# A change to a kernel

A Trainium2 kernel in Tile for eight cores. Each change is traced through the code before it is run; then its result is given, and at the end why.

## The inputs

From the reference program:

~~~python
kernel_name = 'mk_recurrent_d1_jaxref_r4_aa4fe6'
_drawn_inputs = setup_float32
def setup_float32(seed: int=0):
    np.random.seed(seed)
    _w = jnp.asarray
    def _L0_attn_setup():
        import jax, jax.numpy as jnp
        import numpy as np
        D_MODEL = 512
        N_HEADS = 16
        SEQ_LEN = 512
        BATCH = 2
        BIAS_MAX = 8.0
        def alibi_bias(n_heads, seq_len, dtype):
            pos = jnp.arange(1 - seq_len, 1, dtype=dtype)
            m = jnp.arange(1, n_heads + 1, dtype=dtype) * (BIAS_MAX / n_heads)
            slopes = 1.0 / 2.0 ** m
            return pos[None, :] * slopes[:, None]
        key = jax.random.key(0)
        k1, k2, k3 = jax.random.split(key, 3)
        s = 1.0 / np.sqrt(D_MODEL)
        x = jax.random.normal(k1, (BATCH, SEQ_LEN, D_MODEL), dtype=jnp.float32)
        Wqkv = jax.random.normal(k2, (3 * D_MODEL, D_MODEL), dtype=jnp.float32) * s
        b_qkv = jnp.zeros((3 * D_MODEL,), dtype=jnp.float32)
        Wout = jax.random.normal(k3, (D_MODEL, D_MODEL), dtype=jnp.float32) * s
        b_out = jnp.zeros((D_MODEL,), dtype=jnp.float32)
        return {'x': x, 'Wqkv': Wqkv, 'b_qkv': b_qkv, 'Wout': Wout, 'b_out': b_out}
    _L0_attn_in = _L0_attn_setup()
    def _L0_ffn_setup():
        import jax, jax.numpy as jnp
        import numpy as np
        DIM = 512
        HIDDEN = 2048
        NUM_EXPERTS = 2
        BATCH, SEQ = (4, 256)
        key = jax.random.key(0)
        k1, k2, k3, k4 = jax.random.split(key, 4)
        x = jax.random.normal(k1, (BATCH, SEQ, DIM), dtype=jnp.float32)
        w_router = jax.random.normal(k2, (NUM_EXPERTS, DIM), dtype=jnp.float32) * (1.0 / np.sqrt(DIM))
        w_fc = jax.random.normal(k3, (NUM_EXPERTS, HIDDEN, DIM), dtype=jnp.float32) * (1.0 / np.sqrt(DIM))
        w_proj = jax.random.normal(k4, (NUM_EXPERTS, DIM, HIDDEN), dtype=jnp.float32) * (1.0 / np.sqrt(HIDDEN))
        return {'x': x, 'w_router': w_router, 'w_fc': w_fc, 'w_proj': w_proj}
    _L0_ffn_in = _L0_ffn_setup()
    _d = {'L0_attn_x': _L0_attn_in['x'], 'L0_attn_Wqkv': _L0_attn_in['Wqkv'], 'L0_attn_b_qkv': _L0_attn_in['b_qkv'], 'L0_attn_Wout': _L0_attn_in['Wout'], 'L0_attn_b_out': _L0_attn_in['b_out'], 'L0_ffn_w_router': _L0_ffn_in['w_router'], 'L0_ffn_w_fc': _L0_ffn_in['w_fc'], 'L0_ffn_w_proj': _L0_ffn_in['w_proj']}
    _x0 = _d['L0_attn_x']
    _d['L0_attn_x'] = jax.random.normal(jax.random.fold_in(jax.random.key(0), 1), (8, 512, 512), dtype=_x0.dtype)
    del _x0
    return _d
def setup_float32(seed=0):
    import zlib
    import numpy as np
    out = dict(_drawn_inputs(seed))
    spreads = {'L0_attn_b_qkv': (0.0, 0.1), 'L0_attn_b_out': (0.0, 0.1)}
    factors = {}
    for name, (base, spread) in spreads.items():
        noise = np.random.default_rng([zlib.crc32(name.encode()), seed]).standard_normal(out[name].shape)
        drawn = base * np.exp(spread * noise) if base else spread * noise
        out[name] = jnp.asarray(drawn.astype(out[name].dtype))
    for name, factor in factors.items():
        out[name] = (out[name] * factor).astype(out[name].dtype)
    return out
def setup_inputs():
    return {k: jnp.asarray(v).astype(jnp.bfloat16) for k, v in setup_float32(0).items()}
~~~

## The kernel

This version passes the check below.

~~~python
import numpy as np
import concourse.bass as bass
from concourse import mybir
from concourse.kernels.custom_comms.operand import get_peer_info
from concourse.libnrt import PhysicalAddress
from concourse.replica_groups import logical_to_physical_core_id
BF = mybir.dt.bfloat16
F32 = mybir.dt.float32
F16 = mybir.dt.float16
I32 = mybir.dt.int32
ACT = mybir.ActivationFunctionType
ALU = mybir.AluOpType
AX = mybir.AxisListType
ET = mybir.EngineType
H = 16
NS = 576
def input_shard_spec():
    return {"L0_attn_x": (("core_a", "core_b", "hbm"), None, None)}
def _qwidth(h):
    return 128 if h < 2 else 256 if h < 5 else 512
def _exp_pieces():
    cols, table = {}, []
    for h in range(H):
        slope = 2.0 ** (-(h + 1) * 0.5)
        R = _qwidth(h)
        for kt in range(4):
            for a in range(0, 512, R):
                if a + R <= 128 * kt:
                    continue
                cols[h, kt, a] = len(table)
                k = 128 * kt + np.arange(128)
                table.append(slope * (k - (a + R / 2)))
    return cols, np.stack(table, 1).astype(np.float32)
EXP = {0: 0, 1: 0, 3: 1, 4: 1}
SLOT = {0: 0, 1: 128, 3: 320, 4: 448}
TBLK = {0: [0, 4], 1: [0, 1, 4, 3], 2: [0, 1, 4, 3], 3: [1, 3, 2]}
def kernel(tc, ins, outs):
    nc = tc.nc
    x, wqkv, bqkv = ins["L0_attn_x"], ins["L0_attn_Wqkv"], ins["L0_attn_b_qkv"]
    wout, bout = ins["L0_attn_Wout"], ins["L0_attn_b_out"]
    wr, wfc, wproj = ins["L0_ffn_w_router"], ins["L0_ffn_w_fc"], ins["L0_ffn_w_proj"]
    out = outs[0]
    V, S, G, PE = nc.vector, nc.scalar, nc.gpsimd, nc.tensor
    ecols, etab = _exp_pieces()
    NE = etab.shape[1]
    p = np.arange(128)
    tok = p[:, None] + 128 * np.arange(4)[None, :]
    blk = np.stack([p, 128 + p, 256 + p % 64, 320 + p, 448 + p], 1)
    thr = np.tile(64.0 * np.arange(9)[None, :], (128, 1))
    slopes = np.tile((2.0 ** (-0.5 * np.arange(1, 17)))[None, :], (128, 1))
    f32c = np.concatenate([etab, 575.0 - tok, blk, thr, slopes, np.tile(tok, (1, 4))], 1).astype(np.float32)
    f16c = np.concatenate([np.eye(128), (p[:, None] < p[None, :])], 1).astype(np.float16)
    f32d = nc.inline_tensor(f32c, name="f32c")
    f16d = nc.inline_tensor(f16c, name="f16c")
    from contextlib import ExitStack
    with ExitStack() as st:
        cst = st.enter_context(tc.sbuf_pool(name="cst", bufs=1))
        wrk = st.enter_context(tc.sbuf_pool(name="wrk", bufs=2))
        psum = st.enter_context(tc.psum_pool(name="psum", bufs=1))
        def ps(tag, bufs, dtype=F32, shape=(128, 512)):
            return psum.tile(list(shape), dtype, name=tag, tag=tag, bufs=bufs)
        x_sb = cst.tile([128, 4, 512], BF, name="x_sb")
        for t in range(4):
            (nc.sync if t % 2 == 0 else S).dma_start(out=x_sb[:, t, :], in_=x[0, t * 128 : (t + 1) * 128, :])
        fc = cst.tile([128, f32c.shape[1]], F32, name="fc")
        hc = cst.tile([128, f16c.shape[1]], F16, name="hc")
        bqk = cst.tile([8, 128], BF, name="bqk")
        wr2 = cst.tile([2, 512], BF, name="wr2")
        brow = cst.tile([1, 1024], BF, name="brow")
        idb = cst.tile([128, 128], BF, name="idb")
        pm = cst.tile([2, 128], BF, name="pm")
        ones16 = cst.tile([128, 128], F16, name="ones16")
        onesb = cst.tile([128, 128], BF, name="onesb")
        zrow = cst.tile([128, 512], BF, name="zrow")
        sched = tc.manual_schedule(engines={ET.PE, ET.Pool, ET.SP})
        sched.__enter__()
        G.dma_start(out=wr2[:], in_=wr[:, :])
        G.dma_start(out=bqk[:], in_=bqkv[0:1024].rearrange("(t p) -> t p", p=128))
        G.memset(pm[:], 1.0)
        G.affine_select(out=pm[:], in_=pm[:], pattern=[[0, 128]], compare_op=ALU.is_ge, fill=-1.0, base=0, channel_multiplier=-1)
        G.memset(idb[:], 1.0)
        G.affine_select(out=idb[:], in_=idb[:], pattern=[[1, 128]], compare_op=ALU.is_equal, fill=0.0, base=0, channel_multiplier=-1)
        G.dma_start(out=brow[:, 0:512], in_=bqkv[1024:1536].unsqueeze(0))
        G.dma_start(out=hc[:], in_=f16d[:, :])
        G.dma_start(out=fc[:], in_=f32d[:, :])
        G.dma_start(out=brow[:, 512:1024], in_=bout[:].unsqueeze(0))
        G.memset(onesb[:], 1.0)
        G.memset(ones16[:], 1.0)
        G.memset(zrow[:], 0.0)
        zrow4 = cst.tile([128, 512], BF, name="zrow4")
        G.memset(zrow4[:], 0.0)
        keep = cst.tile([128, 1], F32, name="keep")
        G.memset(keep[:], 1.0)
        ebias = fc[:, 0:NE]
        c575 = fc[:, NE : NE + 4]
        cblk = fc[:, NE + 4 : NE + 9]
        cthr = fc[:, NE + 9 : NE + 18]
        cslope = fc[:, NE + 18 : NE + 34]
        cqpos = fc[:, NE + 34 : NE + 50]
        id16 = hc[:, 0:128]
        tri16 = hc[:, 128:256]
        epst = cst.tile([128, 1], F32, name="epst")
        V.memset(epst[:], 1e-5)
        warm = cst.tile([128, 512], BF, name="warm")
        V.memset(warm[:], 0.0)
        wact = cst.tile([128, 1], F32, name="wact")
        S.activation(out=wact[:], in_=epst[:], func=ACT.Sqrt)
        woT = cst.tile([128, 4, 512], BF, name="woT")
        wfT = cst.tile([128, 2 * 4 * 2048], BF, name="wfT")
        wpT = cst.tile([128, 2 * 16 * 512], BF, name="wpT")
        xs = cst.tile([128, 4, NS], BF, name="xs")
        qT_all = cst.tile([128, 2048], BF, name="qT")
        kT_all = cst.tile([128, 2048], BF, name="kT")
        qT = [qT_all[:, g * 512 : g * 512 + 512] for g in range(4)]
        kT = [kT_all[:, g * 512 : g * 512 + 512] for g in range(4)]
        v_sb = cst.tile([128, 4, 512], BF, name="v_sb")
        s_sb = cst.tile([128, 4, 512], BF, name="s_sb")
        ctxT_all = cst.tile([128, 2048], BF, name="ctxT")
        ctxT = [ctxT_all[:, g * 512 : g * 512 + 512] for g in range(4)]
        pp_all = cst.tile([128, 5 * 512], BF, name="pp_all")
        ppT = [pp_all[:, b * 512 : b * 512 + 512] for b in range(5)]
        hw = cst.tile([128, 4], F32, name="hw")
        early = late = cst
        dpool = st.enter_context(tc.tile_pool(name="dram", bufs=1, space=bass.MemoryType.DRAM))
        xs_d = dpool.tile([NS, 512], BF, name="xs_d")
        y_d = dpool.tile([NS, 512], BF, name="y_d")
        r0 = cst.tile([128, 4096], BF, name="r0", tag="r0")
        r1 = cst.tile([128, 4096], BF, name="r1", tag="r1")
        wqT = [v.rearrange("p (k n) -> p k n", k=4) for v in (r0[:, 0:2048], r0[:, 2048:4096], r1[:, 0:2048])]
        xnTa = r1[:, 2048:4096].rearrange("p (k n) -> p k n", k=4)
        for i, a, b in ((0, 128, 256), (1, 128, 256), (2, 0, 512), (0, 256, 512), (1, 256, 512), (0, 0, 128), (1, 0, 128)):
            nc.sync.dma_start_transpose(out=wqT[i][:, :, a:b], in_=wqkv[i * 512 + a : i * 512 + b, :])
        wf4 = wfT[:].rearrange("p (e k n) -> p e k n", e=2, k=4)
        wp4 = wpT[:].rearrange("p (e j n) -> p e j n", e=2, j=16)
        wf8 = wfT[:].rearrange("p (e n) -> p e n", n=2048)
        def load_fc(e):
            for q in range(4):
                r = slice(q * 512, q * 512 + 512)
                nc.sync.dma_start_transpose(out=wf4[:, e, :, r], in_=wfc[e, r, :])
        def load_proj(e, qs=(0, 1, 2, 3)):
            for q in qs:
                r = slice(q * 512, q * 512 + 512)
                nc.sync.dma_start_transpose(out=wp4[:, e, q * 4 : q * 4 + 4, :], in_=wproj[e, :, r])
        load_fc(0)
        xn = early.tile([128, 4, 512], BF, name="xn")
        mv = early.tile([128, 4, 2], F32, name="mv")
        rstd = early.tile([128, 4], F32, name="rstd")
        for i in range(9):
            w = ps("av", 2)
            PE.matmul(w[:], lhsT=warm[:, 0:128], rhs=warm[:], start=True, stop=True)
        wdp = ps("s", 4)
        PE.matmul(wdp[:], lhsT=pm[:], rhs=wr2[:], start=True, stop=True)
        wd = wdp[:]
        bvb = cst.tile([128, 512], BF, name="bvb")
        bob = cst.tile([128, 512], BF, name="bob")
        bqkT = cst.tile([128, 8], F32, name="bqkT")
        def bn(t):
            st6 = wrk.tile([128, 6], F32, name="st6")
            V.bn_stats(out=st6[:], in_=x_sb[:, t, :])
            V.bn_aggr(out=mv[:, t, :], in_=st6[:])
            S.activation(out=rstd[:, t : t + 1], in_=mv[:, t, 1:2], func=ACT.Sqrt, bias=epst[:])
        m3 = early.tile([128, 2], F32, name="m3")
        ms3 = early.tile([128, 2], F32, name="ms3")
        def sum3():
            junk = wrk.tile([128, 512], BF, name="lr")
            S.activation(out=junk[:], in_=x_sb[:, 3, :], func=ACT.Copy, accum_out=m3[:, 0:1])
        def square3():
            S.activation(out=ms3[:, 0:1], in_=m3[:, 0:1], func=ACT.Copy, scale=-1.0 / 512)
            junk = wrk.tile([128, 512], BF, name="lr")
            S.activation(out=junk[:], in_=x_sb[:, 3, :], func=ACT.Square, bias=ms3[:, 0:1], accum_out=ms3[:, 1:2])
            S.activation(out=rstd[:, 3:4], in_=ms3[:, 1:2], func=ACT.Sqrt, scale=1.0 / 512, bias=epst[:])
        def center(t):
            return (mv[:, t, 0:1], ALU.subtract) if t < 3 else (ms3[:, 0:1], ALU.add)
        tps = {}
        def router(t):
            junk = wrk.tile([128, 512], F32, name="th")
            V.scalar_tensor_tensor(
                out=junk[:], in0=x_sb[:, t, :], scalar=center(t)[0], in1=wd[:], op0=center(t)[1], op1=ALU.mult,
                accum_out=dl[:, t : t + 1],
            )
        def norm(t):
            V.reciprocal(out=rstd[:, t : t + 1], in_=rstd[:, t : t + 1])
            V.tensor_scalar(
                out=xn[:, t, :], in0=x_sb[:, t, :], scalar1=center(t)[0], scalar2=rstd[:, t : t + 1],
                op0=center(t)[1], op1=ALU.mult,
            )
            tps[t] = tp = ps("hp", 2, BF) if t < 2 else ps("s", 4, BF)
            for k in range(4):
                PE.transpose(tp[:, k * 128 : (k + 1) * 128], xn[:, t, k * 128 : (k + 1) * 128], idb[:])
            for i in range((2, 1, 0, 0)[t]):
                w = ps("av", 2)
                PE.matmul(w[:], lhsT=warm[:, 0:128], rhs=warm[:], start=True, stop=True)
            if t == 1:
                bps = ps("av", 2, BF)
                PE.transpose(bps[:, 0:8], bqk[:], idb[0:8, 0:8])
                bb = ps("av", 2)
                PE.matmul(bb[:], lhsT=onesb[0:1, :], rhs=brow[:, 0:512], start=True, stop=True)
                biases.extend((bps, bb))
        biases = []
        def tcopy(t):
            src, dst = tps[t][:].rearrange("p (k q) -> p k q", k=4), xnTa[:, :, t * 128 : (t + 1) * 128]
            S.copy(out=dst, in_=src)
        dl = early.tile([128, 4], F32, name="dl")
        e0 = early.tile([128, 4], F16, name="e0")
        ne0 = early.tile([128, 4], F32, name="ne0")
        sc = early.tile([128, 5], F32, name="sc")
        sci = early.tile([128, 5], I32, name="sci")
        eoi = cst.tile([128, 10], I32, name="eoi")
        sc16 = early.tile([128, 4], F16, name="sc16")
        dn = early.tile([128, 2], F32, name="dn")
        dfirst = tc.manual_schedule(engines={ET.DVE})
        dfirst.__enter__()
        with tc.manual_schedule(engines={ET.Activation}):
            bn(0)
            sum3()
            bn(1)
            square3()
            norm(0)
            bn(2)
            tcopy(0)
            norm(1)
            tcopy(1)
            norm(2)
            tcopy(2)
            norm(3)
            tcopy(3)
            V.tensor_copy(out=bqkT[:], in_=biases[0][:, 0:8])
            for t in range(4):
                router(t)
            S.preload_act_table_set("natural_log_exp_and_others")
            S.copy(out=bvb[:], in_=biases[1][:])
            V.tensor_tensor(out=dl[:], in0=dl[:], in1=rstd[:], op=ALU.mult)
            V.tensor_scalar(out=e0[:], in0=dl[:], scalar1=0.0, scalar2=None, op0=ALU.is_ge)
            V.tensor_scalar(out=ne0[:], in0=dl[:], scalar1=0.0, scalar2=None, op0=ALU.is_lt)
            V.tensor_tensor(out=sc[:, 0:4], in0=ne0[:], in1=c575, op=ALU.mult)
        def val(t):
            a = ps("av", 2)
            for k in range(4):
                PE.matmul(a[:], lhsT=xnTa[:, k, t * 128 : (t + 1) * 128], rhs=wqT[2][:, k, :], start=k == 0, stop=k == 3)
            V.tensor_tensor(out=v_sb[:, t, :], in0=a[:], in1=bvb[:], op=ALU.add)
        def qk(g, parts=(0, 1)):
            for which in parts:
                dst = (qT, kT)[which]
                a = ps("hp", 2)
                o = g * 128
                for k in range(4):
                    PE.matmul(a[:], lhsT=wqT[which][:, k, o : o + 128], rhs=xnTa[:, k, :], start=k == 0, stop=k == 3)
                bc = bqkT[:, which * 4 + g : which * 4 + g + 1]
                if g == 1:
                    S.activation(out=dst[g], in_=a[:], func=ACT.Identity, bias=bc)
                else:
                    V.tensor_scalar(out=dst[g], in0=a[:], scalar1=bc, scalar2=None, op0=ALU.add)
        def reload():
            nc.sync.dma_start(out=wfT[:, 0:8192], in_=wfT[:, bass.ds(emid * 8192, 8192)])
            nc.sync.dma_start(out=wpT[:, 0:8192], in_=wpT[:, bass.ds(emid * 8192, 8192)])
        scale = 32.0 ** -0.5
        fsum = cst.tile([128, 10], F32, name="fsum")
        pts = {}
        later = []
        def do_later(n):
            for f, c in later[:n]:
                f(c)
            del later[:n]
        def scores(g, kt):
            q0 = 128 * kt
            pt = late.tile([128, 4, 512 - q0], BF, name=f"pt{kt}", bufs=2)
            sps = [ps("s", 4) for i in range(4)]
            for i in range(4):
                r = slice(32 * i, 32 * i + 32)
                PE.matmul(sps[i][:, q0:512], lhsT=kT[g][r, q0 : q0 + 128], rhs=qT[g][r, q0:512], start=True, stop=True)
            for i in range(4):
                h = 4 * g + i
                R = _qwidth(h)
                for a in range(0, 512, R):
                    lo, hi = max(a, q0), a + R
                    if hi <= lo:
                        continue
                    c = ecols[h, kt, a]
                    S.activation(
                        out=pt[:, i, lo - q0 : hi - q0], in_=sps[i][:, lo:hi], func=ACT.Exp, bias=ebias[:, c : c + 1], scale=scale
                    )
            G.affine_select(
                out=pt[:, :, 0:128], in_=pt[:, :, 0:128], pattern=[[0, 4], [1, 128]], compare_op=ALU.is_ge, fill=0.0,
                base=0, channel_multiplier=-1,
            )
            pts[g, kt] = pt
        def av(g):
            dp = ps("s", 4) if g == 3 else ps("av", 2)
            cp = ps("av", 2)
            for kt in range(4):
                for i in range(4):
                    r = slice(32 * i, 32 * i + 32)
                    PE.matmul(dp[r, 128 * kt : 512], lhsT=onesb[:, 0:32], rhs=pts[g, kt][:, i, :], start=kt == 0, stop=kt == 3, tile_position=(0, 32 * i))
            for kt in range(4):
                for i in range(4):
                    h = 4 * g + i
                    r = slice(32 * i, 32 * i + 32)
                    PE.matmul(cp[r, 128 * kt : 512], lhsT=v_sb[:, kt, h * 32 : h * 32 + 32], rhs=pts[g, kt][:, i, :], start=kt == 0, stop=kt == 3, tile_position=(0, 32 * i))
            dsb = wrk.tile([128, 512], F32, name="dsb")
            if g:
                S.activation(out=dsb[:], in_=dp[:], func=ACT.Ln)
                rd = wrk.tile([128, 512], F32, name="csb")
                S.activation(out=rd[:], in_=dsb[:], func=ACT.Exp, scale=-1.0, accum_out=fsum[:, g : g + 1])
                def check(c):
                    junk = wrk.tile([128, 512], BF, name="u")
                    V.tensor_scalar(
                        out=junk[:], in0=dsb[:], scalar1=43.0, scalar2=0.0, op0=ALU.is_lt, op1=ALU.add, accum_out=fsum[:, 4 + g : 5 + g]
                    )
                def divide(c):
                    V.tensor_tensor(out=ctxT[g], in0=cp[:], in1=rd[:], op=ALU.mult)
                later.extend([(check, 0), (divide, 0)])
                return
            csb = wrk.tile([128, 512], F32, name="csb")
            S.activation(out=dsb[:], in_=dp[:], func=ACT.Copy, accum_out=fsum[:, g : g + 1])
            S.copy(out=csb[:], in_=cp[:])
            def piece(c):
                r = slice(c * 128, c * 128 + 128)
                V.reciprocal(out=dsb[:, r], in_=dsb[:, r])
            def divide(c):
                G.tensor_tensor(out=ctxT[g], in0=csb[:], in1=dsb[:], op=ALU.mult)
            def total(c):
                junk = wrk.tile([128, 512], BF, name="u")
                S.activation(out=junk[:], in_=dsb[:], func=ACT.Copy, accum_out=fsum[:, 4 + g : 5 + g])
            later.extend((piece, c) for c in range(4))
            later.extend([(total, 0), (divide, 0)])
        def exact_attention():
            iok = wrk.tile([128, 512], F32, name="th")
            G.iota(iok[:], pattern=[[1, 512]], base=0, channel_multiplier=0, allow_small_or_imprecise_dtypes=True)
            with tc.For_i(0, 16, 1) as n:
                if True:
                    g = n // 4
                    kst = wrk.tile([128, 512], BF, name="lr", tag="lr")
                    V.tensor_copy(out=kst[:], in_=kT_all[:, bass.ds(g * 512, 512)])
                    vst = wrk.tile([128, 4, 128], BF, name="lm", tag="lm")
                    V.tensor_copy(out=vst[:], in_=v_sb[:, :, bass.ds(g * 128, 128)])
                    slp = wrk.tile([128, 4], F32, name="slp")
                    V.tensor_copy(out=slp[:], in_=cslope[:, bass.ds(g * 4, 4)])
                    qst = wrk.tile([128, 128], BF, name="qst")
                    V.tensor_copy(out=qst[:], in_=qT_all[:, bass.ds(n * 128, 128)])
                    qp = wrk.tile([128, 1], F32, name="qp")
                    V.tensor_copy(out=qp[:], in_=cqpos[:, bass.ds(n, 1)])
                    cp = ps("s", 4)
                    for i in range(4):
                        r = slice(32 * i, 32 * i + 32)
                        sp = ps("hp", 2)
                        PE.matmul(sp[:], lhsT=qst[r, :], rhs=kst[r, :], start=True, stop=True)
                        bt = wrk.tile([128, 512], F32, name="dsb")
                        V.tensor_scalar(out=bt[:], in0=iok[:], scalar1=qp[:], scalar2=-1e30, op0=ALU.is_gt, op1=ALU.mult)
                        V.scalar_tensor_tensor(out=bt[:], in0=iok[:], scalar=slp[:, i : i + 1], in1=bt[:], op0=ALU.mult, op1=ALU.add)
                        V.scalar_tensor_tensor(out=bt[:], in0=sp[:], scalar=scale, in1=bt[:], op0=ALU.mult, op1=ALU.add)
                        nm = wrk.tile([128, 1], F32, name="nm")
                        V.tensor_reduce(out=nm[:], in_=bt[:], axis=AX.X, op=ALU.max)
                        V.tensor_scalar(out=nm[:], in0=nm[:], scalar1=-1.0, scalar2=None, op0=ALU.mult)
                        den = wrk.tile([128, 1], F32, name="den")
                        S.activation(out=bt[:], in_=bt[:], func=ACT.Exp, bias=nm[:], accum_out=den[:])
                        V.reciprocal(out=den[:], in_=den[:])
                        pn = wrk.tile([128, 512], BF, name="u")
                        V.tensor_scalar(out=pn[:], in0=bt[:], scalar1=den[:], scalar2=None, op0=ALU.mult)
                        tp = ps("hp", 2, BF)
                        for kt in range(4):
                            PE.transpose(tp[:, kt * 128 : kt * 128 + 128], pn[:, kt * 128 : kt * 128 + 128], idb[:])
                        pT = wrk.tile([128, 512], BF, name="pT")
                        S.copy(out=pT[:], in_=tp[:])
                        for kt in range(4):
                            PE.matmul(
                                cp[r, 0:128], lhsT=vst[:, kt, r], rhs=pT[:, kt * 128 : kt * 128 + 128],
                                start=kt == 0, stop=kt == 3, tile_position=(0, 32 * i),
                            )
                    V.tensor_copy(out=ctxT_all[:, bass.ds(n * 128, 128)], in_=cp[:, 0:128])
        def outproj(t):
            a = ps("s", 4)
            for g in range(4):
                PE.matmul(a[:], lhsT=ctxT[g][:, t * 128 : (t + 1) * 128], rhs=woT[:, g, :], start=g == 0, stop=g == 3)
            V.tensor_tensor(out=s_sb[:, t, :], in0=a[:], in1=bob[:], op=ALU.add)
        def slots():
            rp = ps("av", 2)
            for t in range(4):
                for tt in range(t + 1):
                    PE.matmul(
                        rp[:, t : t + 1], lhsT=tri16 if tt == t else ones16[:], rhs=e0[:, tt : tt + 1], start=tt == 0, stop=tt == t
                    )
            for tt in range(4):
                PE.matmul(rp[:, 4:5], lhsT=ones16[:], rhs=e0[:, tt : tt + 1], start=tt == 0, stop=tt == 3)
            for tt in range(3):
                PE.matmul(rp[:, 5:6], lhsT=ones16[:], rhs=e0[:, tt : tt + 1], start=tt == 0, stop=tt == 2)
            V.tensor_tensor(out=sc[:, 0:4], in0=sc[:, 0:4], in1=rp[:, 0:4], op=ALU.add)
            V.tensor_tensor(out=sc[:, 4:5], in0=cblk[:, 0:1], in1=rp[:, 4:5], op=ALU.add)
            V.tensor_copy(out=sci[:], in_=sc[:])
            eo = early.tile([128, 9], F32, name="eo")
            V.tensor_scalar(out=eo[:], in0=cthr, scalar1=rp[:, 4:5], scalar2=4.0, op0=ALU.is_ge, op1=ALU.mult)
            V.tensor_copy(out=eoi[:, 0:9], in_=eo[:])
            V.tensor_scalar(out=eoi[:, 9:10], in0=cthr[:, 4:5], scalar1=rp[:, 4:5], scalar2=None, op0=ALU.is_ge)
            V.tensor_scalar(out=dn[:, 0:1], in0=rp[:, 4:5], scalar1=256.0, scalar2=None, op0=ALU.subtract)
            V.tensor_scalar(out=dn[:, 1:2], in0=rp[:, 5:6], scalar1=192.0, scalar2=None, op0=ALU.subtract)
            V.tensor_tensor(out=dn[:], in0=dn[:], in1=dn[:], op=ALU.mult)
            V.tensor_scalar(out=fsum[:, 8:10], in0=dn[:], scalar1=4096.5, scalar2=1e30, op0=ALU.is_gt, op1=ALU.mult)
            V.tensor_copy(out=sc16[:], in_=sc[:, 0:4])
            scat = []
            for t in range(5):
                scat.append(G.indirect_dma_start(
                    out=xs_d[:, :], out_offset=bass.IndirectOffsetOnAxis(ap=sci[0 : 128 if t < 4 else 64, t : t + 1], axis=0),
                    in_=xn[:, t, :] if t < 4 else zrow[0:64, :], in_offset=None,
                ))
            for i in range(5):
                for j in range(i):
                    tc.declare_no_dep(scat[i].ins, scat[j].ins, reason="every slot is written once")
        def weights():
            ab = early.tile([128, 4], F32, name="ab")
            V.tensor_scalar(out=ab[:], in0=dl[:], scalar1=-1.0, scalar2=None, op0=ALU.mult)
            V.tensor_tensor(out=ab[:], in0=ab[:], in1=dl[:], op=ALU.min)
            S.activation(out=ab[:], in_=ab[:], func=ACT.Exp)
            V.tensor_scalar(out=ab[:], in0=ab[:], scalar1=1.0, scalar2=None, op0=ALU.add)
            V.reciprocal(out=hw[:], in_=ab[:])
        qk(1)
        slots()
        weights()
        dfirst.__exit__(None, None, None)
        val(0)
        scores(1, 0)
        qk(2, (0,))
        val(1)
        val(2)
        scores(1, 1)
        qk(2, (1,))
        bb = ps("av", 2)
        PE.matmul(bb[:], lhsT=onesb[0:1, :], rhs=brow[:, 512:1024], start=True, stop=True)
        S.copy(out=bob[:], in_=bb[:])
        scores(1, 2)
        val(3)
        qk(3, (0,))
        scores(1, 3)
        qk(3, (1,))
        scores(2, 0)
        qk(0)
        scores(2, 1)
        nc.sync.dma_start_transpose(out=xs[:, :, :], in_=xs_d[:, :])
        load_proj(0)
        load_fc(1)
        load_proj(1)
        nc.sync.dma_start_transpose(out=woT[:, :, :], in_=wout[:, :])
        emid = nc.values_load(
            eoi[0:1, 9:10], engines=[ET.SP], min_val=0, max_val=1, skip_runtime_bounds_check_because="a comparison result",
        )
        scb = early.tile([128, 4, 128], F16, name="scb")
        G.tensor_copy(out=scb[:], in_=sc16[:].unsqueeze(2).to_broadcast([128, 4, 128]))
        def unpermuter():
            srp = ps("av", 2)
            for t in range(4):
                PE.matmul(srp[:, t * 128 : (t + 1) * 128], lhsT=scb[:, t, :], rhs=id16, start=True, stop=True)
            srow = early.tile([128, 512], F16, name="srow")
            V.tensor_copy(out=srow[:], in_=srp[:])
            for b in range(5):
                V.tensor_scalar(out=ppT[b], in0=srow[:], scalar1=cblk[:, b : b + 1], scalar2=None, op0=ALU.is_equal)
        big = cst
        recv = []
        for i in range(4):
            rt = cst.tile([128, 4096 if i < 2 else 3584], BF, name=f"r{i}", tag=f"r{i}")[:, 0:3584]
            a = 0
            for n in (512,) if i < 3 else (256, 256):
                recv.append(rt[:, 7 * a : 7 * (a + n)].rearrange("p (r d) -> p r d", r=7))
                a += n
        ysb, asb, yps = {}, {}, {}
        y_all = late.tile([128, 5 * 512], BF, name="y_all")
        for b in range(5):
            ysb[b] = y_all[:, b * 512 : b * 512 + 512]
        def fcg(b, jg):
            if jg == 0:
                asb[b] = late.tile([128, 16, 128], BF, name="a_sb", bufs=2)
            hp = ps("hp", 2)
            for jj in range(4):
                j = jg * 4 + jj
                for k in range(4):
                    PE.matmul(
                        hp[:, jj * 128 : (jj + 1) * 128], lhsT=wf4[:, EXP[b], k, j * 128 : (j + 1) * 128],
                        rhs=xs[:, k, SLOT[b] : SLOT[b] + 128], start=k == 0, stop=k == 3,
                    )
            hv = hp[:].rearrange("p (j q) -> p j q", j=4)
            lr = wrk.tile([128, 4, 128], BF, name="lr")
            lm = wrk.tile([128, 4, 128], BF, name="lm")
            if b == 3 or (b == 4 and jg > 1):
                S.activation(out=lr[:], in_=hv, func=ACT.Abs, scale=0.5)
            else:
                V.tensor_scalar(out=lr[:], in0=hv, scalar1=0.5, scalar2=None, op0=ALU.mult)
            V.tensor_tensor(out=lm[:], in0=hv, in1=lr[:], op=ALU.max)
            eng = G if b < 2 or (b == 4 and jg < 1) else V
            eng.tensor_tensor(out=asb[b][:, jg * 4 : jg * 4 + 4, :], in0=lm[:], in1=lm[:], op=ALU.mult)
            do_later(1)
        def proj(b, j0, j1):
            if j0 == 0:
                yps[b] = ps("av", 2)
            yp = yps[b]
            do_later(2)
            for j in range(j0, j1):
                PE.matmul(yp[:], lhsT=asb[b][:, j, :], rhs=wp4[:, EXP[b], j, :], start=j == 0, stop=j == 15)
            if j1 == 16:
                if b < 3:
                    V.tensor_copy(out=ysb[b][:], in_=yp[:])
                elif b == 3:
                    outcome(b)
        def outcome(b):
            V.scalar_tensor_tensor(
                out=ysb[b][:], in0=yps[b][:], scalar=keep[:], in1=zrow[:] if b == 3 else zrow4[:], op0=ALU.mult, op1=ALU.add
            )
        def mid_fc(m):
            hp = ps("hp", 2)
            for k in range(4):
                for q in range(2):
                    PE.matmul(
                        hp[64 * q : 64 * q + 64, :], lhsT=xs[:, k, 256:320], rhs=wf4[:, 0, k, (2 * m + q) * 512 : (2 * m + q + 1) * 512],
                        start=k == 0, stop=k == 3, tile_position=(0, 64 * q),
                    )
            lr = wrk.tile([128, 512], BF, name="lr")
            lm = wrk.tile([128, 512], BF, name="lm")
            S.activation(out=lr[:], in_=hp[:], func=ACT.Abs, scale=0.5)
            V.tensor_tensor(out=lm[:], in0=hp[:], in1=lr[:], op=ALU.max)
            if m:
                V.tensor_tensor(out=a2m[:, m, :], in0=lm[:], in1=lm[:], op=ALU.mult)
            else:
                S.activation(out=a2m[:, m, :], in_=lm[:], func=ACT.Square)
        def mid_turn(m):
            tp = ps("hp", 2, BF)
            for c in range(4):
                PE.transpose(tp[:, c * 128 : c * 128 + 128], a2m[:, m, c * 128 : c * 128 + 128], idb[:])
            if m:
                V.tensor_copy(out=atm[:, 512:1024], in_=tp[:])
            else:
                S.copy(out=atm[:, 0:512], in_=tp[:])
        a2m = xn[:, 0:2, :]
        atm = xn[:, 2:4, :].rearrange("p a b -> p (a b)")
        def mid_proj(c0, c1, half=None):
            if half != 1:
                yps[2, c0] = ps("av", 2)
            yp = yps[2, c0]
            for n in range(8) if half is None else range(half * 4, half * 4 + 4):
                m, c = divmod(n, 4)
                for q in range(2):
                    PE.matmul(
                        yp[64 * q : 64 * q + 64, 0 : c1 - c0], lhsT=atm[:, n * 128 + q * 64 : n * 128 + q * 64 + 64],
                        rhs=wp4[:, 0, (2 * m + q) * 4 + c, c0:c1], start=n == 0, stop=n == 7, tile_position=(0, 64 * q),
                    )
            if half == 0:
                return
            if c0:
                S.copy(out=ysb[2][:, c0:c1], in_=yp[:, 0 : c1 - c0])
            else:
                V.tensor_copy(out=ysb[2][:, c0:c1], in_=yp[:, 0 : c1 - c0])
        def exact_experts():
            with tc.For_i(0, 16, 1) as j:
                for proj_w in (False, True):
                    wn = wrk.tile([128, 4, 128], BF, name="lm")
                    if proj_w:
                        src = wproj[0, :, bass.ds(j * 128, 128)].rearrange("(c p) n -> p c n", p=128)
                    else:
                        src = wfc[0, bass.ds(j * 128, 128), :].rearrange("p (c n) -> p c n", c=4)
                    nc.sync.dma_start(out=wn[:], in_=src)
                    tp = ps("hp", 2, BF)
                    for c in range(4):
                        PE.transpose(tp[:, c * 128 : c * 128 + 128], wn[:, c, :], idb[:])
                    if proj_w:
                        S.copy(out=wpT[:, bass.ds(j * 512, 512)], in_=tp[:])
                    else:
                        S.copy(out=wf4[:, 0, :, bass.ds(j * 128, 128)], in_=tp[:].rearrange("p (c n) -> p c n", c=4))
            with tc.For_i(0, 9, 1) as i:
                eh = wrk.tile([128, 1], I32, name="eh")
                V.tensor_copy(out=eh[:], in_=eoi[:, bass.ds(i, 1)])
                eo = nc.values_load(
                    eh[0:1, 0:1], engines=[ET.DVE], min_val=0, max_val=4, skip_runtime_bounds_check_because="a comparison result times 4",
                )
                xh = wrk.tile([128, 4, 64], BF, name="u")
                V.tensor_copy(out=xh[:], in_=xs[:, :, bass.ds(i * 64, 64)])
                yac = wrk.tile([64, 512], F32, name="csb")
                V.memset(yac[:], 0.0)
                with tc.For_i(0, 16, 1) as j:
                    wk = wrk.tile([128, 4, 128], BF, name="lr")
                    V.tensor_copy(out=wk[:], in_=wf8[:, bass.ds(eo, 4), bass.ds(j * 128, 128)])
                    wj = wrk.tile([128, 512], BF, name="pT")
                    V.tensor_copy(out=wj[:], in_=wpT[:, bass.ds(eo * 2048 + j * 512, 512)])
                    hp = ps("hp", 2)
                    for k in range(4):
                        PE.matmul(hp[:, 0:64], lhsT=wk[:, k, :], rhs=xh[:, k, :], start=k == 0, stop=k == 3)
                    lm = wrk.tile([128, 2, 64], F32, name="lm")
                    V.tensor_scalar(out=lm[:, 0, :], in0=hp[:, 0:64], scalar1=0.5, scalar2=None, op0=ALU.mult)
                    V.tensor_tensor(out=lm[:, 1, :], in0=hp[:, 0:64], in1=lm[:, 0, :], op=ALU.max)
                    a = wrk.tile([128, 64], BF, name="qst")
                    V.tensor_tensor(out=a[:], in0=lm[:, 1, :], in1=lm[:, 1, :], op=ALU.mult)
                    yf = ps("s", 4)
                    PE.matmul(yf[0:64, :], lhsT=a[:], rhs=wj[:], start=True, stop=True)
                    V.tensor_tensor(out=yac[:], in0=yf[0:64, :], in1=yac[:], op=ALU.add)
                yh = wrk.tile([64, 512], BF, name="th")
                V.tensor_copy(out=yh[:], in_=yac[:])
                nc.sync.dma_start(out=y_d[bass.ds(i * 64, 64), :], in_=yh[:])
            V.memset(pp_all[:], 0.0)
            V.memset(keep[:], 0.0)
            for t, b, dst in ((0, 0, ysb[0]), (1, 4, zrow4[:]), (2, 3, zrow[:]), (3, 1, ysb[1])):
                G.indirect_dma_start(
                    out=dst, out_offset=None, in_=y_d[:, :], in_offset=bass.IndirectOffsetOnAxis(ap=sci[:, t : t + 1], axis=0),
                )
                V.tensor_copy(out=ppT[b][:, t * 128 : t * 128 + 128], in_=idb[:])
        ot = {}
        def gate(gp, t, c0, c1, o):
            u = wrk.tile([128, 512], BF, name="u")[:, 0 : c1 - c0]
            S.activation(out=u, in_=gp[:, c0:c1], func=ACT.Silu, scale=hw[:, t : t + 1])
            V.tensor_tensor(out=u, in0=u, in1=s_sb[:, t, c0:c1], op=ALU.mult)
            V.tensor_tensor(out=o, in0=u, in1=x_sb[:, t, c0:c1], op=ALU.add)
        def unperm(gp, t, blocks, first, last, c0=0, c1=512):
            for n, b in enumerate(blocks):
                PE.matmul(
                    gp[:, c0:c1], lhsT=ppT[b][:, t * 128 : (t + 1) * 128], rhs=ysb[b][:, c0:c1],
                    start=first and n == 0, stop=last and n == len(blocks) - 1,
                )
        def combine(t, gp=None):
            if gp is None:
                gp = ps("s", 4)
                unperm(gp, t, TBLK[t], True, True)
            else:
                unperm(gp, t, TBLK[t][-1:], False, True)
            ot[t] = late.tile([128, 512], BF, name=f"o{t}")
            gate(gp, t, 0, 512, ot[t][:])
        dsched = tc.manual_schedule(engines={ET.DVE})
        dsched.__enter__()
        fcg(0, 0)
        av(1)
        fcg(0, 1)
        scores(2, 2)
        fcg(0, 2)
        scores(2, 3)
        fcg(0, 3)
        scores(0, 0)
        fcg(1, 0)
        av(2)
        fcg(1, 1)
        scores(0, 1)
        proj(0, 0, 8)
        fcg(1, 2)
        scores(0, 2)
        proj(0, 8, 16)
        scores(0, 3)
        fcg(1, 3)
        scores(3, 0)
        fcg(4, 0)
        av(0)
        scores(3, 1)
        unpermuter()
        proj(1, 0, 8)
        fcg(4, 1)
        scores(3, 2)
        proj(1, 8, 16)
        scores(3, 3)
        reload()
        fcg(4, 2)
        av(3)
        pid = nc.sync.partition_id()
        with tc.collective(replica_groups=[list(range(8))], shared_outs=recv, sems=5) as cc:
            def send(i):
                for arm in tc.SwitchCoreId([ET.Pool], n=128):
                    rank = arm.logical % 8
                    base = arm.logical - rank
                    if rank == 0:
                        total = 0
                        for r in range(1, 8):
                            src = PhysicalAddress.from_phys(logical_to_physical_core_id(base + r, arm.node_id_4), node_id=arm.node_id_4)
                            total += bin(get_peer_info(src, arm.pa).peer_dma_mask).count("1")
                        cc.wait_entry_barrier(synchronizes=[recv[i]])
                        cc.wait_inc(cc.sems[i], total, acquire=[recv[i]])
                    else:
                        dst = PhysicalAddress.from_phys(logical_to_physical_core_id(base, arm.node_id_4), node_id=arm.node_id_4)
                        pi = get_peer_info(arm.pa, dst)
                        cc.remote_dma(
                            recv[i][:, rank - 1], ot[i][:], remote_sem=cc.sems[i], pid=pi.peer_pid,
                            routing_id=pi.peer_routing_id, dma_engine_mask=pi.peer_dma_mask,
                        )
            part = [(0, 0, 512), (1, 0, 512), (2, 0, 512), (3, 0, 256), (3, 256, 512)]
            def store(*turns):
                with tc.If(pid == 0):
                    for n, pieces in enumerate(turns):
                        for i in pieces:
                            t, c0, c1 = part[i]
                            r = slice(t * 128, t * 128 + 128)
                            if n % 2 == 0:
                                nc.sync.dma_start(out=out[0, r, c0:c1], in_=ot[i][:])
                            else:
                                nc.sync.dma_start(out=out[1:8, r, c0:c1].rearrange("r p d -> p r d"), in_=recv[i])
            do_later(len(later))
            V.tensor_scalar(out=fsum[:, 5:8], in0=fsum[:, 5:8], scalar1=511.5, scalar2=1e30, op0=ALU.is_lt, op1=ALU.mult)
            V.tensor_scalar(out=fsum[:, 1:4], in0=fsum[:, 1:4], scalar1=1e7, scalar2=None, op0=ALU.mult)
            fok = cst.tile([128, 10], F32, name="fok")
            fcnt = cst.tile([128, 1], F32, name="fcnt")
            V.tensor_scalar(out=fok[:], in0=fsum[:], scalar1=1e25, scalar2=0.0, op0=ALU.is_lt, op1=ALU.add, accum_out=fcnt[:])
            fcg(4, 3)
            fc16 = cst.tile([128, 1], F16, name="fc16")
            V.tensor_copy(out=fc16[:], in_=fcnt[:])
            fcg(3, 0)
            proj(4, 0, 8)
            fp = ps("s", 4)
            PE.matmul(fp[:, 0:1], lhsT=ones16[:], rhs=fc16[:], start=True, stop=True)
            flag = cst.tile([128, 1], I32, name="flag")
            V.tensor_copy(out=flag[:], in_=fp[:, 0:1])
            fcg(3, 1)
            proj(4, 8, 16)
            good = nc.values_load(
                flag[0:1, 0:1], min_val=0, max_val=1280, skip_runtime_bounds_check_because="a count of at most 1280",
            )
            with tc.If(good < 1280):
                exact_experts()
                exact_attention()
            outcome(4)
            fcg(3, 2)
            outproj(0)
            fcg(3, 3)
            combine(0)
            outproj(1)
            send(0)
            proj(3, 0, 16)
            store([0], [0])
            gp, t = {}, 3
            gp[1] = ps("s", 4)
            unperm(gp[1], 1, TBLK[1][:-1], True, False)
            mid_fc(0)
            combine(1, gp[1])
            send(1)
            outproj(2)
            combine(2)
            send(2)
            store([1], [1])
            mid_fc(1)
            mid_turn(0)
            outproj(3)
            for c in (0, 256):
                gp[c] = ps("s", 4)
                unperm(gp[c], t, TBLK[t][:-1], True, False, c, c + 256)
                ot[3 + c // 256] = late.tile([128, 256], BF, name=f"o{3 + c // 256}")
            mid_turn(1)
            def last(i, c):
                unperm(gp[c], t, TBLK[t][-1:], False, True, c, c + 256)
                gate(gp[c], t, c, c + 256, ot[i][:])
                send(i)
            mid_proj(0, 256)
            mid_proj(256, 512, 0)
            last(3, 0)
            mid_proj(256, 512, 1)
            last(4, 256)
            store([2], [2], [3], [3], [4], [4])
        dsched.__exit__(None, None, None)
        sched.__exit__(None, None, None)
~~~

## The check

Each version is built for the chip and then run in the instruction-level simulator with its race detector on. The run must end, and the outputs must be finite and agree with the reference within bounds. A version can fail by a data race, a semaphore race, a deadlock, NaN or inf, wrong values, a read of memory that it has not written, or a refusal by the build. The simulator fills memory that was never written with NaN and refuses most reads of bytes that still belong to an earlier tile. Tile gives a tile its slot at its first write; tiles of one tag take their slots in the order in which the code first writes them, while other ready work may be reordered; a deadlock over slots is found when the kernel is built. The race detector takes semaphore waits and drains, with what follows from them, as order. Queue order serves between TensorE's matmuls and transposes, except in the row-tile case below; on another engine it does not order a compute instruction's write after an earlier compute instruction's read, whatever the distance. It also counts as data races, when nothing orders them, two engines on one PSUM bank and 32-partition quadrant, reads included; two matmuls from different row tiles of one tiling mode into one bank and quadrant; and two Pool instructions in which different Q7 cores both read or both write the same 16 partitions, the cores being counted from each operand's start partition. A wait on an engine's compute instruction covers its earlier compute instructions. Most reads of SBUF or PSUM bytes last written under another tensor's name are refused, padding included.

## Change 1, to the kernel above

~~~diff
--- before.py
+++ after.py
@@ -33,7 +33,8 @@
     return cols, np.stack(table, 1).astype(np.float32)
 EXP = {0: 0, 1: 0, 3: 1, 4: 1}
 SLOT = {0: 0, 1: 128, 3: 320, 4: 448}
-TBLK = {0: [0, 4], 1: [0, 1, 4, 3], 2: [0, 1, 4, 3], 3: [1, 3, 2]}
+TBLK = {0: [0, 4], 1: [0, 4, 5], 2: [5, 1, 3], 3: [1, 3, 2]}
+HALVES = {1: (1, 3), 2: (4, 0)}
 def kernel(tc, ins, outs):
     nc = tc.nc
     x, wqkv, bqkv = ins["L0_attn_x"], ins["L0_attn_Wqkv"], ins["L0_attn_b_qkv"]
@@ -66,7 +67,8 @@
         hc = cst.tile([128, f16c.shape[1]], F16, name="hc")
         bqk = cst.tile([8, 128], BF, name="bqk")
         wr2 = cst.tile([2, 512], BF, name="wr2")
-        brow = cst.tile([1, 1024], BF, name="brow")
+        yh_all = cst.tile([128, 1024], BF, name="yh_all")
+        brow = yh_all[0:1, :]
         idb = cst.tile([128, 128], BF, name="idb")
         pm = cst.tile([2, 128], BF, name="pm")
         ones16 = cst.tile([128, 128], F16, name="ones16")
@@ -117,7 +119,9 @@
         s_sb = cst.tile([128, 4, 512], BF, name="s_sb")
         ctxT_all = cst.tile([128, 2048], BF, name="ctxT")
         ctxT = [ctxT_all[:, g * 512 : g * 512 + 512] for g in range(4)]
-        pp_all = cst.tile([128, 5 * 512], BF, name="pp_all")
+        pp_all = cst.tile([128, 5 * 512 + 256], BF, name="pp_all")
+        pph = {t: pp_all[:, 2432 + t * 128 : 2560 + t * 128] for t in (1, 2)}
+        yhs = {t: yh_all[:, t * 512 - 512 : t * 512] for t in (1, 2)}
         ppT = [pp_all[:, b * 512 : b * 512 + 512] for b in range(5)]
         hw = cst.tile([128, 4], F32, name="hw")
         early = late = cst
@@ -187,7 +191,7 @@
             tps[t] = tp = ps("hp", 2, BF) if t < 2 else ps("s", 4, BF)
             for k in range(4):
                 PE.transpose(tp[:, k * 128 : (k + 1) * 128], xn[:, t, k * 128 : (k + 1) * 128], idb[:])
-            for i in range((2, 1, 0, 0)[t]):
+            for i in range((2, 0, 0, 0)[t]):
                 w = ps("av", 2)
                 PE.matmul(w[:], lhsT=warm[:, 0:128], rhs=warm[:], start=True, stop=True)
             if t == 1:
@@ -207,7 +211,7 @@
         sci = early.tile([128, 5], I32, name="sci")
         eoi = cst.tile([128, 10], I32, name="eoi")
         sc16 = early.tile([128, 4], F16, name="sc16")
-        dn = early.tile([128, 2], F32, name="dn")
+        dn = early.tile([128, 3], F32, name="dn")
         dfirst = tc.manual_schedule(engines={ET.DVE})
         dfirst.__enter__()
         with tc.manual_schedule(engines={ET.Activation}):
@@ -254,7 +258,7 @@
             nc.sync.dma_start(out=wfT[:, 0:8192], in_=wfT[:, bass.ds(emid * 8192, 8192)])
             nc.sync.dma_start(out=wpT[:, 0:8192], in_=wpT[:, bass.ds(emid * 8192, 8192)])
         scale = 32.0 ** -0.5
-        fsum = cst.tile([128, 10], F32, name="fsum")
+        fsum = cst.tile([128, 11], F32, name="fsum")
         pts = {}
         later = []
         def do_later(n):
@@ -285,7 +289,7 @@
             )
             pts[g, kt] = pt
         def av(g):
-            dp = ps("s", 4) if g == 3 else ps("av", 2)
+            dp = ps("s", 4) if g in (0, 2, 3) else ps("av", 2)
             cp = ps("av", 2)
             for kt in range(4):
                 for i in range(4):
@@ -383,6 +387,8 @@
                 PE.matmul(rp[:, 4:5], lhsT=ones16[:], rhs=e0[:, tt : tt + 1], start=tt == 0, stop=tt == 3)
             for tt in range(3):
                 PE.matmul(rp[:, 5:6], lhsT=ones16[:], rhs=e0[:, tt : tt + 1], start=tt == 0, stop=tt == 2)
+            for tt in range(2):
+                PE.matmul(rp[:, 6:7], lhsT=ones16[:], rhs=e0[:, tt : tt + 1], start=tt == 0, stop=tt == 1)
             V.tensor_tensor(out=sc[:, 0:4], in0=sc[:, 0:4], in1=rp[:, 0:4], op=ALU.add)
             V.tensor_tensor(out=sc[:, 4:5], in0=cblk[:, 0:1], in1=rp[:, 4:5], op=ALU.add)
             V.tensor_copy(out=sci[:], in_=sc[:])
@@ -392,8 +398,9 @@
             V.tensor_scalar(out=eoi[:, 9:10], in0=cthr[:, 4:5], scalar1=rp[:, 4:5], scalar2=None, op0=ALU.is_ge)
             V.tensor_scalar(out=dn[:, 0:1], in0=rp[:, 4:5], scalar1=256.0, scalar2=None, op0=ALU.subtract)
             V.tensor_scalar(out=dn[:, 1:2], in0=rp[:, 5:6], scalar1=192.0, scalar2=None, op0=ALU.subtract)
+            V.tensor_scalar(out=dn[:, 2:3], in0=rp[:, 6:7], scalar1=128.0, scalar2=None, op0=ALU.subtract)
             V.tensor_tensor(out=dn[:], in0=dn[:], in1=dn[:], op=ALU.mult)
-            V.tensor_scalar(out=fsum[:, 8:10], in0=dn[:], scalar1=4096.5, scalar2=1e30, op0=ALU.is_gt, op1=ALU.mult)
+            V.tensor_scalar(out=fsum[:, 8:11], in0=dn[:], scalar1=4096.5, scalar2=1e30, op0=ALU.is_gt, op1=ALU.mult)
             V.tensor_copy(out=sc16[:], in_=sc[:, 0:4])
             scat = []
             for t in range(5):
@@ -424,7 +431,7 @@
         qk(2, (1,))
         bb = ps("av", 2)
         PE.matmul(bb[:], lhsT=onesb[0:1, :], rhs=brow[:, 512:1024], start=True, stop=True)
-        S.copy(out=bob[:], in_=bb[:])
+        V.tensor_copy(out=bob[:], in_=bb[:])
         scores(1, 2)
         val(3)
         qk(3, (0,))
@@ -497,6 +504,7 @@
                     V.tensor_copy(out=ysb[b][:], in_=yp[:])
                 elif b == 3:
                     outcome(b)
+                    V.tensor_copy(out=yhs[1][64:128, :], in_=ysb[3][64:128, :])
         def outcome(b):
             V.scalar_tensor_tensor(
                 out=ysb[b][:], in0=yps[b][:], scalar=keep[:], in1=zrow[:] if b == 3 else zrow4[:], op0=ALU.mult, op1=ALU.add
@@ -604,8 +612,9 @@
             V.tensor_tensor(out=o, in0=u, in1=x_sb[:, t, c0:c1], op=ALU.add)
         def unperm(gp, t, blocks, first, last, c0=0, c1=512):
             for n, b in enumerate(blocks):
+                pp, y = (pph[t], yhs[t]) if b == 5 else (ppT[b][:, t * 128 : (t + 1) * 128], ysb[b])
                 PE.matmul(
-                    gp[:, c0:c1], lhsT=ppT[b][:, t * 128 : (t + 1) * 128], rhs=ysb[b][:, c0:c1],
+                    gp[:, c0:c1], lhsT=pp, rhs=y[:, c0:c1],
                     start=first and n == 0, stop=last and n == len(blocks) - 1,
                 )
         def combine(t, gp=None):
@@ -649,6 +658,12 @@
         reload()
         fcg(4, 2)
         av(3)
+        for t in (1, 2):
+            for q in range(2):
+                r, b = slice(64 * q, 64 * q + 64), HALVES[t][q]
+                G.tensor_copy(out=pph[t][r, :], in_=ppT[b][r, t * 128 : t * 128 + 128])
+                if b < 2:
+                    G.tensor_copy(out=yhs[t][r, :], in_=ysb[b][r, :])
         pid = nc.sync.partition_id()
         with tc.collective(replica_groups=[list(range(8))], shared_outs=recv, sems=5) as cc:
             def send(i):
@@ -683,7 +698,7 @@
             do_later(len(later))
             V.tensor_scalar(out=fsum[:, 5:8], in0=fsum[:, 5:8], scalar1=511.5, scalar2=1e30, op0=ALU.is_lt, op1=ALU.mult)
             V.tensor_scalar(out=fsum[:, 1:4], in0=fsum[:, 1:4], scalar1=1e7, scalar2=None, op0=ALU.mult)
-            fok = cst.tile([128, 10], F32, name="fok")
+            fok = cst.tile([128, 11], F32, name="fok")
             fcnt = cst.tile([128, 1], F32, name="fcnt")
             V.tensor_scalar(out=fok[:], in0=fsum[:], scalar1=1e25, scalar2=0.0, op0=ALU.is_lt, op1=ALU.add, accum_out=fcnt[:])
             fcg(4, 3)
@@ -698,12 +713,13 @@
             fcg(3, 1)
             proj(4, 8, 16)
             good = nc.values_load(
-                flag[0:1, 0:1], min_val=0, max_val=1280, skip_runtime_bounds_check_because="a count of at most 1280",
+                flag[0:1, 0:1], min_val=0, max_val=1408, skip_runtime_bounds_check_because="a count of at most 1408",
             )
-            with tc.If(good < 1280):
+            with tc.If(good < 1408):
                 exact_experts()
                 exact_attention()
             outcome(4)
+            G.tensor_copy(out=yhs[2][0:64, :], in_=ysb[4][0:64, :])
             fcg(3, 2)
             outproj(0)
             fcg(3, 3)
~~~

### Trace

1. Hunks in the diff's order.
- `TBLK` for t=1 and t=2 gets a pseudo-block 5; `HALVES` is new.
- `brow` becomes row 0 of `yh_all` [128,1024].
- `pp_all` grows by 256 columns; `pph` and `yhs` are views.
- One warm matmul on tag `av` goes.
- `dn`, `fsum` and `fok` grow by one column, and `slots` gains column 6 of `rp`.
- `dp` of av(0) and av(2) moves from tag `av` to `s`.
- The `bob` copy moves from ScalarE to VectorE.
- `proj(3)` adds a VectorE copy into `yhs[1][64:128]`.
- `unperm` picks `pph`/`yhs` for block 5.
- After `av(3)` six Pool copies are added; after `outcome(4)` one more.
- The count becomes 1408.

2. Does the block mapping cover every token? An expert-0 token has slot = rank; an expert-1 token has slot 575 minus the expert-1 tokens before it. The new test gives n(256) in 64..192, and the old one gives n(384) in 128..256. For t=1, expert 0 reaches slot 191 at most: block 0 and rows 0..63 of block 1. Expert 1 goes from 575 down to 384: block 4 and rows 64..127 of block 3. `HALVES[1] = (1, 3)` matches. For t=2, expert 0 has slots 64..255: rows 64..127 of block 0, and block 1. Expert 1 has 511..320: rows 0..63 of block 4, and block 3. `HALVES[2] = (4, 0)` matches. The values are right.

3. Views: `2432 + t * 128` gives 2560..2688 for t=1 and 2688..2816 for t=2. `ppT[4]` ends at 2560 and the tile has 2816 columns. `yhs[1]` is 0..512 and `yhs[2]` is 512..1024, in bounds.

4. Is every byte of `yhs` written before its matmul? `yhs[1]` gets rows 0..63 from `ysb[1]` after `av(3)` and rows 64..127 in `proj(3, 0, 16)`; `combine(1, gp[1])` comes after both. `yhs[2]` gets rows 64..127 after `av(3)` and rows 0..63 after `outcome(4)`; `combine(2)` is later. The same tile holds the biases in row 0, whose matmuls precede the overwrites in program order, so the write after read is a tracked dependency. Both `pph` views are full after q=0 and q=1.

5. Count: 11 columns times 128 is 1408. Written columns are 0, 1..3, 4, 5..7 and 8..10. A count of 11 is exact in fp16 and the sum is fp32 in PSUM. Column 6 of `rp` opens with start=True after the other groups have closed, so clearing the bits costs no data.

6. Fallback path: `V.memset(pp_all[:], 0.0)` also zeroes both `pph` views. With the new lists t=1 still has block 4, t=2 block 3 and t=3 block 1, where the diagonals go. `yhs` is finite there.

7. Could tag `av` or `s` lock? av(1) leaves `cp` until `divide`, emitted in `fcg(0, 2)`. av(2)'s `cp` is released in `proj(0, 0, 8)` by `do_later(2)`, while `yps[0]` takes the other slot. av(0)'s `dp` and `cp` have only ScalarE readers inside `av`. The two moved `dp` tiles in `s` are likewise read by ScalarE alone. No cycle.

8. Space in bytes per partition, each tile rounded to 32. The `cst` tiles from `x_sb` to `hw`, `pp_all` at 5632 and `fc` at 544 (NE = 82) included: 113,056. r0..r3 add 30,720; `xn` 4,096; biases and small tiles up to `flag` 2,816; `scb` and `srow` 2,048; the `pt` tiles 20,480; `y_all` 5,120; `a_sb` 8,192; the `o` tiles 4,096. `wrk` is 2 x 10,688 = 21,376. The total is 212,000 against 208 KiB = 212,992, so it fits, with 992 to spare on the printed tiles.

9. The new Pool copies: operands are bf16 in SBUF, legal for GpSimd. Their neighbours matter, because some start at partition 64. In issue order after `fcg(4, 2)`:
- the deferred `G.tensor_tensor(out=ctxT[g], in0=csb[:], in1=dsb[:], op=ALU.mult)` of av(0), 128 partitions from 0;
- `pph[1][0:64]`, `yhs[1][0:64]`;
- `pph[1][64:128]` from `ppT[3][64:128]`;
- `pph[2][0:64]`, `pph[2][64:128]`, `yhs[2][64:128]`.
Is the divide really there? After av(0), `later` holds four pieces, total and divide. `proj(1, 0, 8)` takes two, `fcg(4, 1)` one, `proj(1, 8, 16)` two, and `fcg(4, 2)` the divide. Yes.

10. Which Q7 cores touch partitions 64..127? In the divide, counted from start 0, cores 4..7. In the `pph[1][64:128]` copy, counted from start 64, cores 0..3, for both read and write. So different cores both read, and both write, the same 16-partition groups; the check names that pair as a data race unless ordered.

11. Is there a wait between them? The copy reads `ppT[3]`, written by VectorE in `unpermuter`; its destination has no earlier user. The copies before it need VectorE's `ysb[1]` and an old TensorE read of row 0. None of these waits for the divide's completion, and `ctxT[0]` is not used until `outproj`. The Trainium skill's GPSIMD reference says consecutive Pool instructions are no barrier: a core starts the next one when its own share is finished. Core 0 can thus be on partitions 64..79 while core 4 is still in the divide. No byte is shared, so no data dependency calls for a semaphore. The Trainium skill does not say whether a wait is added for such a pair, and no printed line supplies one.

12. The last Pool copy, `yhs[2][0:64]`, starts at 0 and touches only partitions 0..63, so it adds nothing. In the passing version the Pool compute operands all start at partition 0, so there the core mapping is always the same.

13. Weighing: mapping, slots, space and written bytes close. The one open fault is the partition-64 copies against the 128-partition divide just before, with different Q7 cores on the same partitions and no wait. The forecast is a data race, with the reservation that an unseen wait could order the pair.

Verdict before the run: it fails with a data race (chance of passing: 39 in 100).

### Result

The version passed the check.

## Why change 1 passed

A near version was refused by the build:

~~~text
ValueError: Not enough space for pool "wrk" with 20.875 kb per partition, max_allocated=0 in MemoryType.SB. There was 19.6875 kb per partition left
Pool allocated at kernel.py:80
~~~

From that version to this one:

~~~diff
--- before.py
+++ after.py
@@ -68,5 +68,6 @@
         bqk = cst.tile([8, 128], BF, name="bqk")
         wr2 = cst.tile([2, 512], BF, name="wr2")
-        brow = cst.tile([1, 1024], BF, name="brow")
+        yh_all = cst.tile([128, 1024], BF, name="yh_all")
+        brow = yh_all[0:1, :]
         idb = cst.tile([128, 128], BF, name="idb")
         pm = cst.tile([2, 128], BF, name="pm")
@@ -121,5 +122,4 @@
         pp_all = cst.tile([128, 5 * 512 + 256], BF, name="pp_all")
         pph = {t: pp_all[:, 2432 + t * 128 : 2560 + t * 128] for t in (1, 2)}
-        yh_all = cst.tile([128, 1024], BF, name="yh_all")
         yhs = {t: yh_all[:, t * 512 - 512 : t * 512] for t in (1, 2)}
         ppT = [pp_all[:, b * 512 : b * 512 + 512] for b in range(5)]
~~~

Space is where it could most easily have broken, and the run pins this. In the near version `brow` was a separate `[1, 1024]` BF tile beside `yh_all`. The SBUF allocator reserves a tile's bytes on all 128 partitions, so `brow` cost 2,048 bytes. The message asks 20.875 KiB for `wrk` where 19.6875 KiB was left: 1,216 bytes short. `brow = yh_all[0:1, :]` returns 2,048 bytes, so 832 remain.

The sharing is sound. `brow` is row 0 of the same tile, so no foreign name is read. Its bias matmuls come earlier in the code than the copies into `yhs`, and Tile orders that overwrite after the reads. All 128 rows of each `yhs` half are written before the unpermuting matmul.

The Pool pair of the divide and the copies starting at partition 64 is a real hazard if unordered. The pass means the detector found it ordered. Tile generates the semaphores, so a generated wait is likely; no printed line shows it.

On a chip. No chip run of this version is shown, and a pass in the simulator leaves that open.

The trace in hindsight. Step 11 went wrong: "no printed line supplies one" was taken, in step 13, as ground for a race. The core count in step 10 is correct, but the kernel writes no ordinary engine waits at all; Tile generates them. Their absence from the source could not show that this pair was unordered. The same-engine wait itself is not printed, so the code shows only that the step's evidence was insufficient.

Step 8 formed the deciding space total and reached the right side, with `wrk` at 21,376 bytes agreeing with the message. Its spare is wrong: the near version's 20,160 bytes left, plus 2,048, less 21,376, gives 832, not 992. The forecast should have given more weight to steps 4 and 8, which close the sharing of `yh_all` and the space.

To carry over. When a new full-height tile nearly fills SBUF, total the reserved bytes, charging a one-row tile its free size on every partition, and check that any shared row's old reads precede the new writes in the code. Under Tile, a missing printed wait alone does not show that two Pool instructions are unordered.
